# A change to a kernel

A Trainium2 kernel in Tile for eight cores. Each change is traced through the code before it is run; then its result is given, and at the end why.

## The inputs

From the reference program:

~~~python
kernel_name = 'mk_prb_d2_jaxref_r8_00fd4c'
~~~

The reference program's inputs, by name, type and shape, before any split over the cores:

~~~text
L0_attn_query: bfloat16 [2, 512, 256]
L0_attn_w_q: bfloat16 [256, 2048]
L0_attn_b_q: bfloat16 [2048]
L0_attn_w_k: bfloat16 [256, 2048]
L0_attn_b_k: bfloat16 [2048]
L0_attn_w_v: bfloat16 [256, 2048]
L0_attn_b_v: bfloat16 [2048]
L0_attn_w_o: bfloat16 [2048, 256]
L0_attn_b_o: bfloat16 [256]
L0_ffn_sim_matrix: bfloat16 [256, 32]
L0_ffn_gates: bfloat16 [32]
L0_ffn_w_q: bfloat16 [32, 64, 256]
L0_ffn_w_k: bfloat16 [32, 64, 256]
L0_ffn_w_v: bfloat16 [32, 64, 256]
L0_ffn_o_weights: bfloat16 [32, 64, 256]
L1_attn_Wq: bfloat16 [256, 256]
L1_attn_bq: bfloat16 [256]
L1_attn_Wk: bfloat16 [256, 256]
L1_attn_bk: bfloat16 [256]
L1_attn_Wv: bfloat16 [256, 256]
L1_attn_bv: bfloat16 [256]
L1_attn_Wo: bfloat16 [256, 256]
L1_attn_bo: bfloat16 [256]
L1_ffn_gate_weight: bfloat16 [8, 256]
L1_ffn_gate_up_proj: bfloat16 [8, 1024, 256]
L1_ffn_down_proj: bfloat16 [8, 256, 512]
~~~

## The kernel

This version passes the check below. Parts that the changes do not touch are left out, as marked.

~~~python
import math
from contextlib import ExitStack
import ml_dtypes
import numpy as np
import concourse.bass as bass
import concourse.tile as tile
from concourse import mybir
from concourse.libnrt import (
    PhysicalAddress,
    get_dma_mask_from_physical,
    logical_to_physical_core_id,
)
BF = mybir.dt.bfloat16
F32 = mybir.dt.float32
U32 = mybir.dt.uint32
POOL = mybir.EngineType.Pool
ALU = mybir.AluOpType
ACTF = mybir.ActivationFunctionType
AX = mybir.AxisListType
NEG = -1e30
C8 = ("core_a", "core_b", "hbm")
C4 = ("core_b", "hbm")
# ... lines 23 to 35 left out
def _peers(arm):
    base = arm.logical - arm.logical % 8
    res = []
    for r in range(8):
        ph = logical_to_physical_core_id(base + r, arm.node_id_4)
        res.append((PhysicalAddress.from_phys(ph), get_dma_mask_from_physical(arm.pa.phys, ph)))
    return res
def _pick(masks, per):
    taken = 0
    res = [0] * len(masks)
    for k in sorted(range(len(masks)), key=lambda i: bin(masks[i]).count("1")):
        free = [e for e in range(16) if (masks[k] >> e) & 1 and not (taken >> e) & 1][:per]
        assert len(free) == per, (masks, per)
        res[k] = sum(1 << e for e in free)
        taken |= res[k]
    return res
def _consts():
# ... lines 53 to 63 left out
    iota8 = np.tile(np.arange(8, dtype=np.float32)[None, :], (128, 1))
# ... lines 65 to 73 left out
    for _ in range(3):
# ... lines 75 to 92 left out
def kernel(tc, ins, outs):
    nc = tc.nc
    PE, ACT, DVE, GP, SP = nc.tensor, nc.scalar, nc.vector, nc.gpsimd, nc.sync
    ET = mybir.EngineType
    I = ins
# ... lines 98 to 105 left out
    with (
        tc.sbuf_pool(name="sb", bufs=1) as sb,
        tc.sbuf_pool(name="wk", bufs=3) as wk,
        tc.psum_pool(name="psA", bufs=3) as psA,
        tc.psum_pool(name="psB", bufs=2) as psB,
        tc.psum_pool(name="psC", bufs=3) as psC,
        tc.manual_schedule(engines={ET.PE, ET.Activation, ET.DVE, ET.Pool, ET.SP}),
    ):
        def T(shape, dt, name):
            return sb.tile(shape, dt, name=name)
        def two(shape, dt, name):
            return [T(shape, dt, name + "ab"[k]) for k in range(2)]
        recv1 = two([128, 2, 256], BF, "recv1")
        XT = two([128, 8, 2, 64], BF, "XT")
# ... lines 120 to 140 left out
        simb = T([128, 2, 32], BF, "simb")
# ... lines 142 to 147 left out
        fv = T([128, 16, 256], BF, "fv")
        SP.dma_start(out=fv[:], in_=I["L0_ffn_w_v"].rearrange("e (s h) c -> (e s) h c", s=4))
        fo = T([128, 16, 256], BF, "fo")
# ... lines 151 to 176 left out
        qkv = qk_d[:, 0, :].rearrange("p (g n c) -> p g n c", g=4, n=4)
# ... lines 178 to 182 left out
        jdv = DVE.partition_id() % 4
# ... lines 184 to 209 left out
        xnT = T([128, 2, 512], BF, "xnT")
        def ln0_stats(hf):
            for t in (2 * hf, 2 * hf + 1):
                st = wk.tile([128, 6], F32, name="bnst")
                DVE.bn_stats(out=st[:], in_=xt[:, t, :])
                DVE.bn_aggr(out=mv0[:, t, :], in_=st[:])
            ve = T([128, 2], F32, "ve0%d" % hf)
            DVE.tensor_scalar(out=ve[:], in0=mv0[:, 2 * hf:2 * hf + 2, 1], scalar1=1e-5, scalar2=None, op0=ALU.add)
            GP.tensor_tensor(out=rs0[:, 2 * hf:2 * hf + 2], in0=ve[:], in1=mh[:], op=ALU.pow)
        def ln0_norm(hf):
            for t in (2 * hf, 2 * hf + 1):
                DVE.tensor_scalar(out=xnb[:, t, :], in0=xt[:, t, :], scalar1=mv0[:, t, 0:1], scalar2=rs0[:, t:t + 1], op0=ALU.subtract, op1=ALU.mult)
        def ln0_T(hf):
            pt = psB.tile([128, 2, 256], BF, name="tpb", tag="b")
            for a in range(2):
                for t in range(2):
                    PE.transpose(pt[:, a, t * 128:(t + 1) * 128], xnb[:, 2 * hf + t, a * 128:(a + 1) * 128], ident)
            DVE.tensor_copy(out=xnT[:, :, 256 * hf:256 * hf + 256], in_=pt[:])
        bT = T([128, 12], F32, "bT")
        bqs = T([128, 4], F32, "bqs")
        def bias0():
            pb = psC.tile([128, 12], BF, name="pbias", tag="c")
            PE.transpose(pb[:], brow[:], ident[0:12, 0:12])
            DVE.tensor_copy(out=bT[:], in_=pb[:])
            DVE.tensor_scalar(out=bqs[:], in0=bT[:, 0:4], scalar1=SC0, scalar2=None, op0=ALU.mult)
        qT = T([128, 4, 512], BF, "qT")
        kT = T([128, 4, 512], BF, "kT")
        vv = T([128, 4, 4, 129], BF, "vv")
        GP.memset(vv[:, :, :, 128:129], 1.0)
        def qk_proj(h, hf):
            c0 = 256 * hf
            pq = psA.tile([128, 512], F32, name="pq", tag="a")
            for k, nm in enumerate("qk"):
                for a in range(2):
                    PE.matmul(pq[:, 256 * k:256 * k + 256], lhsT=wsb[nm][:, a, h * 128:(h + 1) * 128], rhs=xnT[:, a, c0:c0 + 256], start=a == 0, stop=a == 1)
            ACT.activation(out=qT[:, h, c0:c0 + 256], in_=pq[:, 0:256], func=ACTF.Identity, bias=bqs[:, h:h + 1], scale=SC0)
            ACT.activation(out=kT[:, h, c0:c0 + 256], in_=pq[:, 256:512], func=ACTF.Identity, bias=bT[:, 4 + h:5 + h])
        def v_proj(t):
            pv = psA.tile([128, 512], F32, name="pv", tag="a")
            for a in range(2):
                PE.matmul(pv[:], lhsT=xnT[:, a, t * 128:(t + 1) * 128], rhs=wsb["v"][:, a, :], start=a == 0, stop=a == 1)
            dst, src = vv[:, t, :, 0:128], pv[:].rearrange("p (h d) -> p h d", h=4)
            if t % 2:
                ACT.copy(out=dst, in_=src)
            else:
                DVE.tensor_copy(out=dst, in_=src)
        OT = two([128, 4, 256], BF, "OT")
        class Unit:
            def mx(self):
                self.nm = wk.tile([128, 1], F32, name="nm", bufs=6)
                DVE.tensor_reduce(out=self.nm[:], in_=self.S[:, 0:self.N], axis=AX.X, op=ALU.max, negate=True)
            def e(self):
                N = self.N
                self.P = wk.tile([128, 512], BF, name="P", bufs=5)
                ACT.activation(out=self.P[:, 0:N], in_=self.S[:, 0:N], func=ACTF.Exp, bias=self.nm[:])
            def t1(self):
                N, pp, eng = self.N, self.pp, self.ev
                self.PT = wk.tile([128, 512], BF, name="PT", bufs=4)
                if eng:
                    ACT.copy(out=self.PT[:, 0:N], in_=pp[:, 0:N])
                else:
                    DVE.tensor_copy(out=self.PT[:, 0:N], in_=pp[:, 0:N])
        pos = {}
        class U0(Unit):
            ev = 0
            def __init__(self, h, n):
                self.h, self.n, self.N = h, n, 128 * (n + 1)
            def s(self):
                h, n, N = self.h, self.n, self.N
                self.S = psA.tile([128, 512], F32, name="S", tag="a")
                PE.matmul(self.S[:, 0:N], lhsT=qT[:, h, n * 128:(n + 1) * 128], rhs=kT[:, h, 0:N], start=True, stop=True)
                PE.matmul(self.S[:, N - 128:N], lhsT=ident, rhs=maskd, start=False, stop=True, skip_group_check=True)
            def t0(self):
                pp = psB.tile([128, 512], BF, name="pp", tag="b")
                for kb in range(self.n + 1):
                    PE.transpose(pp[:, kb * 128:(kb + 1) * 128], self.P[:, kb * 128:(kb + 1) * 128], ident)
                self.pp = pp
            def p(self):
                h, n = self.h, self.n
                n2 = n % 2
                if n2 == 0:
                    pos[0] = psC.tile([128, 2, 129], F32, name="po", tag="c")
# ... lines 292 to 294 left out
                if n2:
                    rr = wk.tile([128, 2], F32, name="rr")
                    DVE.reciprocal(out=rr[:], in_=po[:, :, 128])
                    self.O = wk.tile([128, 2, 128], BF, name="On", bufs=3)
                    for k in range(2):
                        ACT.activation(out=self.O[:, k, :], in_=po[:, k, 0:128], func=ACTF.Copy, scale=rr[:, k:k + 1])
            def q(self):
                h, n = self.h, self.n
                if n % 2:
                    pt = psB.tile([128, 2, 128], BF, name="pot", tag="b")
                    for k in range(2):
                        PE.transpose(pt[:, k, :], self.O[:, k, :], ident)
                    dst = OT[n // 2][:, h, :].rearrange("p (j n i) -> p n j i", n=2, j=4)
                    src = pt[:].rearrange("p n (j i) -> p n j i", j=4)
                    if h % 2:
                        ACT.activation(out=dst, in_=src, func=ACTF.Identity, bias=bT[:, 8 + h:9 + h])
                    else:
                        DVE.tensor_scalar(out=dst, in0=src, scalar1=bT[:, 8 + h:9 + h], scalar2=None, op0=ALU.add)
        wvd = T([128, 2, 64], BF, "wvd")
        wodT = T([128, 2, 64], BF, "wodT")
        wod = T([64, 256], BF, "wod")
        cT = T([64, 128], BF, "cT")
        def gating():
            rsp = T([128, 4, 2], BF, "rsp")
            DVE.tensor_copy(out=rsp[:, :, 0], in_=rs0[:])
            DVE.tensor_tensor(out=rsp[:, :, 1], in0=rs0[:], in1=rsp[:, :, 0], op=ALU.subtract)
            mr = T([128, 4], F32, "mr")
            DVE.tensor_tensor(out=mr[:], in0=rs0[:], in1=mv0[:, :, 0], op=ALU.mult)
            mrp = T([128, 4, 2], BF, "mrp")
            DVE.tensor_copy(out=mrp[:, :, 0], in_=mr[:])
            DVE.tensor_tensor(out=mrp[:, :, 1], in0=mr[:], in1=mrp[:, :, 0], op=ALU.subtract)
            ps = psC.tile([128, 3, 2], F32, name="psr", tag="c")
            for a in range(2):
                for t in range(4):
                    PE.matmul(ps[:, a, :], lhsT=xt[:, t, a * 128:(a + 1) * 128], rhs=rsp[:, t, :], start=t == 0, stop=t == 3)
            for t in range(4):
                PE.matmul(ps[:, 2, :], lhsT=onesb[:], rhs=mrp[:, t, :], start=t == 0, stop=t == 3)
            yield
            sm = T([128, 2, 33], F32, "sm")
            simf = T([128, 2, 32], F32, "simf")
            GP.tensor_copy(out=simf[:], in_=simb[:])
            DVE.tensor_tensor(out=sm[:, :, 0:32], in0=simb[:], in1=simb[:], op=ALU.mult)
            s3 = T([128, 3], F32, "s3")
            DVE.tensor_reduce(out=s3[:], in_=ps[:], axis=AX.X, op=ALU.add)
            sr = T([128, 2], F32, "sr")
            DVE.tensor_scalar(out=sr[:], in0=s3[:, 0:2], scalar1=s3[:, 2:3], scalar2=None, op0=ALU.subtract)
            DVE.tensor_tensor(out=sm[:, :, 32], in0=sr[:], in1=sr[:], op=ALU.mult)
            srb = T([128, 2, 128], F32, "srb")
            for a in range(2):
                DVE.tensor_scalar(out=srb[:, a, :], in0=onesf[:], scalar1=sr[:, a:a + 1], scalar2=None, op0=ALU.mult)
            pn = psC.tile([128, 72], F32, name="pn", tag="c")
            for a in range(2):
                PE.matmul(pn[0:33, 64:65], lhsT=sm[:, a, :], rhs=onesf[:, 0:1], start=a == 0, stop=a == 1)
            for a in range(2):
                PE.matmul(pn[:, 0:32], lhsT=srb[:, a, :], rhs=simf[:, a, :], start=a == 0, stop=a == 1)
            yield
            nrm = T([33, 1], F32, "nrm")
# ... lines 352 to 354 left out
            rn = T([33, 1], F32, "rn")
            GP.tensor_tensor(out=rn[:], in0=nrm[:], in1=mh[0:33, 0:1], op=ALU.pow)
            yield
            th = T([128, 32], F32, "th")
            ACT.activation(out=th[:], in_=gatb[:], func=ACTF.Tanh, scale=0.5)
            dg = T([33, 33], F32, "dg")
            DVE.tensor_scalar(out=dg[:], in0=id33, scalar1=rn[:], scalar2=None, op0=ALU.mult)
            pr = psC.tile([128, 33], F32, name="prn", tag="c")
            PE.matmul(pr[:], lhsT=onesf[0:33, :], rhs=dg[:], start=True, stop=True)
            yield
            DVE.tensor_scalar(out=th[:], in0=th[:], scalar1=0.5, scalar2=0.5, op0=ALU.mult, op1=ALU.add)
            rnb = T([128, 33], F32, "rnb")
            DVE.tensor_copy(out=rnb[:], in_=pr[:])
# ... lines 368 to 371 left out
            nM = T([128, 1], F32, "nM")
            DVE.tensor_reduce(out=nM[:], in_=gr[:], axis=AX.X, op=ALU.max, negate=True)
            mk = T([128, 32], F32, "mk")
            DVE.tensor_scalar(out=mk[:], in0=lg[:], scalar1=0.0, scalar2=None, op0=ALU.is_gt)
            er = T([128, 32], F32, "er")
            ACT.activation(out=er[:], in_=gr[:], func=ACTF.Exp, bias=nM[:])
            yield
            act = T([128, 1], F32, "act")
            DVE.tensor_reduce(out=act[:], in_=mk[:], axis=AX.X, op=ALU.max)
            ina = T([128, 1], F32, "ina")
            DVE.tensor_scalar(out=ina[:], in0=act[:], scalar1=-1.0, scalar2=1.0, op0=ALU.mult, op1=ALU.add)
# ... lines 383 to 388 left out
            ce = T([128, 32], F32, "ce")
            DVE.scalar_tensor_tensor(out=ce[:], in0=lg[:], scalar=lc[:], in1=tri, op0=ALU.is_equal, op1=ALU.mult)
            DVE.tensor_tensor(out=cg[:], in0=cg[:], in1=ce[:], op=ALU.add)
            gc = T([128, 1], F32, "gc")
            DVE.tensor_scalar(out=gc[:], in0=lc[:], scalar1=0.0, scalar2=None, op0=ALU.max)
            ec = T([128, 1], F32, "ec")
            ACT.activation(out=ec[:], in_=gc[:], func=ACTF.Exp, bias=nM[:])
            yield
            rank = T([128, 1], F32, "rank")
            DVE.tensor_reduce(out=rank[:], in_=cg[:], axis=AX.X, op=ALU.add)
            fb = T([128, 1], F32, "fb")
            DVE.scalar_tensor_tensor(out=fb[:], in0=rank[:], scalar=16.0, in1=ina[:], op0=ALU.is_lt, op1=ALU.mult)
# ... lines 401 to 406 left out
            DVE.reciprocal(out=dn[:], in_=dn[:])
            DVE.scalar_tensor_tensor(out=ec[:], in0=ec[:], scalar=mc[:], in1=dn[:], op0=ALU.mult, op1=ALU.mult)
            R = T([128, 4], BF, "R")
            DVE.tensor_scalar(out=R[:], in0=rm, scalar1=ec[:], scalar2=None, op0=ALU.mult)
            yield
            for src, dst in ((fv, wvd), (fo, wodT)):
                pw = psC.tile([128, 2, 16, 4], F32, name="pw", tag="c")
                for a in range(2):
                    for h in range(16):
                        PE.matmul(pw[:, a, h, :], lhsT=src[:, h, a * 128:(a + 1) * 128], rhs=R[:], start=True, stop=True)
                DVE.tensor_copy(out=dst[:].rearrange("p a f -> p (a f)"), in_=pw[:].rearrange("p a h s -> p (a h s)"))
                yield
            pz = psC.tile([64, 256], BF, name="pz", tag="c")
            for a in range(2):
                PE.transpose(pz[:, a * 128:(a + 1) * 128], wodT[:, a, :], ident)
            DVE.tensor_copy(out=wod[:], in_=pz[:])
            xoT = T([128, 2, 4, 32], BF, "xoT")
            for a in range(2):
                DVE.tensor_copy(
                    out=xoT[:, a, :, :],
                    in_=xnT[:, a, :].rearrange("p (n j i) -> p n j i", n=4, j=4)[:, :, bass.ds(jdv, 1), :].rearrange("p n o i -> p n (o i)"),
                )
            pc = psC.tile([64, 128], F32, name="pc", tag="c")
            for a in range(2):
                PE.matmul(pc[:], lhsT=wvd[:, a, :], rhs=xoT[:, a, :, :].rearrange("p n i -> p (n i)"), start=a == 0, stop=a == 1)
            DVE.tensor_copy(out=cT[:], in_=pc[:])
            yield
        guT = T([128, 2, 1024], BF, "guT")
        dpT = T([128, 4, 256], BF, "dpT")
        gwT = T([128, 2, 8], BF, "gwT")
        bT1 = T([64, 12], F32, "bT1")
        def ffn_prep():
            pgw = psC.tile([128, 32], BF, name="pgw", tag="c")
            for a in range(2):
                PE.transpose(pgw[:, 8 * a:8 * a + 8], gw[:, a * 128:(a + 1) * 128], ident[0:8, 0:8])
            PE.transpose(pgw[0:64, 16:28], brow1[:], ident[0:12, 0:12])
            DVE.tensor_copy(out=gwT[:].rearrange("p a e -> p (a e)"), in_=pgw[:, 0:16])
            DVE.tensor_copy(out=bT1[:], in_=pgw[0:64, 16:28])
            yield
            for a in range(2):
                for hh in range(2):
                    pt = psC.tile([128, 512], BF, name="ptw", tag="c")
                    for t in range(4):
                        PE.transpose(pt[:, t * 128:(t + 1) * 128], gu[:, 4 * hh + t, a * 128:(a + 1) * 128], ident)
                    DVE.tensor_copy(out=guT[:, a, 512 * hh:512 * hh + 512], in_=pt[:])
                    yield
            for t2 in range(2):
                pt = psC.tile([128, 2, 256], BF, name="ptw", tag="c")
                for t in range(2):
                    for a in range(2):
                        PE.transpose(pt[:, t, a * 128:(a + 1) * 128], dpw[:, a, (2 * t2 + t) * 128:(2 * t2 + t + 1) * 128], ident)
                ACT.activation(out=dpT[:, 2 * t2:2 * t2 + 2, :], in_=pt[:], func=ACTF.Copy, scale=0.5)
                yield
        part = two([128, 2, 256], BF, "part")
        xT1 = two([128, 2, 64], BF, "xT1")
# ... lines 462 to 466 left out
        fin = two([64, 256], BF, "fin")
# ... lines 468 to 471 left out
        stack = ExitStack()
        def open_collective():
            nonlocal cc, s1, s2, skv, s3, s4
            GP.memset(recv4[0][:], 0)
            GP.memset(recv4[1][:], 0)
            cc = stack.enter_context(tc.collective(
                replica_groups=[list(range(8))],
                shared_outs=[t[:] for t in (*recv1, *XT, *recvK, *recvV, *recv3, *recv4)],
                sems=10,
            ))
            s1, s2, skv, s3, s4 = (cc.sems[2 * k:2 * k + 2] for k in range(5))
        def arms():
            for arm in tc.SwitchCoreId([POOL], n=256):
                yield arm.logical % 8, _peers(arm)
        def xfer(peer, mask, sem, pieces):
            d = lambda ap: bass.Dst(ap, rid=peer.rid, pnc=peer.pnc, write_sem=sem.sem)
            if len(pieces) == 1:
                return bass.RemoteDMATransfer(dma_engine_mask=mask, srcs=[pieces[0][0]], dsts=[d(pieces[0][1])], alu_op=0)
            return bass.RemoteDMATransfer(dma_engine_mask=mask, pieces=[([s], [d(t)]) for s, t in pieces], alu_op=0)
        def out_proj(hf):
            pp = psC.tile([128, 2, 256], F32, name="ppart", tag="c")
            for jp in range(2):
                for h in range(4):
                    PE.matmul(pp[:, jp, :], lhsT=OT[hf][:, h, jp * 128:(jp + 1) * 128], rhs=wo[:, h, :], start=h == 0, stop=h == 3)
            ACT.copy(out=part[hf][:], in_=pp[:])
            for me, pr in arms():
                b, m = me - me % 4, me % 4
                ms = _pick([pr[b + k][1] for k in range(4)], 4)
                cc.remote_dma_fused([
                    xfer(pr[b + k][0], ms[k], s1[hf],
                         [(part[hf][64 * (k % 2):64 * (k % 2) + 64, k // 2, :], recv1[hf][64 * (m % 2):64 * (m % 2) + 64, m // 2, :])])
                    for k in range(4)])
            cc.wait_inc(s1[hf], 16, acquire=[recv1[hf][:]])
        def token_chain(hf):
            px = psC.tile([64, 256], F32, name="px", tag="c")
            PE.matmul(px[:], lhsT=onesb[0:1, 0:64], rhs=bo[:, 0, :], start=True, stop=False)
            PE.matmul(px[:], lhsT=cT[:, 64 * hf:64 * hf + 64], rhs=wod[:], start=False, stop=False)
            for r in range(2):
                PE.matmul(px[:], lhsT=id2, rhs=recv1[hf][:, r, :], start=False, stop=r == 1)
            DVE.tensor_tensor(out=x1[hf][:], in0=px[:], in1=xo[hf][:], op=ALU.add)
            st = wk.tile([64, 6], F32, name="bnst1")
            DVE.bn_stats(out=st[:], in_=x1[hf][:])
            mv = T([64, 2], F32, "mv1%d" % hf)
            DVE.bn_aggr(out=mv[:], in_=st[:])
            ve = T([64, 1], F32, "ve1%d" % hf)
            DVE.tensor_scalar(out=ve[:], in0=mv[:, 1:2], scalar1=1e-5, scalar2=None, op0=ALU.add)
            rs = T([64, 1], F32, "rs1%d" % hf)
            GP.tensor_tensor(out=rs[:], in0=ve[:], in1=mh[0:64, 0:1], op=ALU.pow)
            yield
            xh = wk.tile([64, 256], BF, name="xh", bufs=2)
            DVE.tensor_scalar(out=xh[:], in0=x1[hf][:], scalar1=mv[:, 0:1], scalar2=rs[:], op0=ALU.subtract, op1=ALU.mult)
            pt = psC.tile([128, 2, 64], BF, name="pt1", tag="c")
            for a in range(2):
                PE.transpose(pt[:, a, :], xh[:, a * 128:(a + 1) * 128], ident[0:64, 0:64])
            DVE.tensor_copy(out=xT1[hf][:], in_=pt[:])
            xTd = wk.tile([128, 2, 2, 64], BF, name="xTd", bufs=2)
            ACT.copy(out=xTd[:], in_=pt[:].unsqueeze(2).to_broadcast([128, 2, 2, 64]))
            for me, pr in arms():
                ms = _pick([pr[k][1] for k in range(8)], 2)
                cc.remote_dma_fused([xfer(pr[k][0], ms[k], s2[hf], [(xT1[hf][:], XT[hf][:, me, :, :])]) for k in range(8)])
            cc.wait_inc(s2[hf], 16, acquire=[XT[hf][:]])
            pk = psC.tile([128, 4, 64], F32, name="pk1", tag="c")
            for g in range(4):
                for a in range(2):
                    PE.matmul(pk[:, g, :], lhsT=w1k[:, a, g * 64:g * 64 + 128], rhs=xT1[hf][:, a, :], start=a == 0, stop=a == 1)
            pv = psC.tile([64, 256], F32, name="pv1", tag="c")
            for a in range(2):
                PE.matmul(pv[:], lhsT=xT1[hf][:, a, :], rhs=w1v[:, a, :], start=a == 0, stop=a == 1)
            ACT.copy(out=V1[hf][:, :, 0:64], in_=pv[:].rearrange("p (g d) -> p g d", g=4))
            DVE.tensor_tensor(
                out=K1[hf][:], in0=pk[0:64, :, :], in1=bT1[:, 4:8].unsqueeze(2).to_broadcast([64, 4, 64]), op=ALU.add)
            for me, pr in arms():
                b, m = me - me % 4, me % 4
# ... lines 545 to 549 left out
                    for k in range(4)])
            cc.wait_inc(skv[hf], 16, acquire=[recvK[hf][:], recvV[hf][:]])
            yield
            pq = psC.tile([128, 4, 64], F32, name="pq1", tag="c")
            for g in range(4):
                for a in range(2):
                    PE.matmul(pq[:, g, :], lhsT=w1q[:, a, g * 64:g * 64 + 128], rhs=xT1[hf][:, a, :], start=a == 0, stop=a == 1)
            Q1 = wk.tile([64, 4, 64], BF, name="Q1", bufs=2)
            DVE.tensor_tensor(out=Q1[:], in0=pq[0:64, :, :], in1=bT1[:, 0:4].unsqueeze(2).to_broadcast([64, 4, 64]), op=ALU.add)
            for g in range(4):
                (DVE if g < 2 else GP).tensor_tensor(
                    out=Qz[hf][0:64, g, :].rearrange("p (n h i) -> p n h i", n=2, h=4),
                    in0=Q1[:, g, :].rearrange("p (n i) -> p n i", n=2).unsqueeze(2).to_broadcast([64, 2, 4, 32]),
                    in1=blk4.unsqueeze(1).unsqueeze(3).to_broadcast([64, 2, 4, 32]), op=ALU.mult)
            xf = wk.tile([64, 256], F32, name="xf", bufs=2)
            GP.tensor_scalar(out=xf[:], in0=x1[hf][:], scalar1=mv[:, 0:1], scalar2=rs[:], op0=ALU.subtract, op1=ALU.mult)
            xl = wk.tile([64, 256], BF, name="xl", bufs=2)
            GP.tensor_tensor(out=xl[:], in0=xf[:], in1=xh[:], op=ALU.subtract)
            yield
            yield
            pt2 = psC.tile([128, 2, 64], BF, name="pt2", tag="c")
            for a in range(2):
                PE.transpose(pt2[:, a, :], xl[:, a * 128:(a + 1) * 128], ident[0:64, 0:64])
            xTl = wk.tile([128, 2, 2, 64], BF, name="xTl", bufs=2)
            DVE.tensor_copy(out=xTl[:], in_=pt2[:].unsqueeze(2).to_broadcast([128, 2, 2, 64]))
            yield
            pr_ = psC.tile([128, 8], F32, name="prt", tag="c")
            for k, src in enumerate((xTd, xTl)):
                for a in range(2):
                    PE.matmul(pr_[:], lhsT=src[:, a, :, :].rearrange("p d t -> p (d t)"), rhs=gwT[:, a, :], start=k == 0 and a == 0, stop=k == 1 and a == 1)
            nm = lambda s: s + str(hf)
            lr = T([128, 8], F32, nm("lr"))
            DVE.tensor_copy(out=lr[:], in_=pr_[:])
            mx = T([128, 8], F32, nm("mx"))
            DVE.max(out=mx[:], in_=lr[:])
            ix = T([128, 8], U32, nm("ix"))
            DVE.max_index(out=ix[:], in_max=mx[:], in_values=lr[:])
            ixf = T([128, 2], F32, nm("ixf"))
            DVE.tensor_copy(out=ixf[:], in_=ix[:, 0:2])
            dl = T([128, 1], F32, nm("dl"))
            DVE.tensor_tensor(out=dl[:], in0=mx[:, 1:2], in1=mx[:, 0:1], op=ALU.subtract)
            e2 = T([128, 1], F32, nm("e2"))
            ACT.activation(out=e2[:], in_=dl[:], func=ACTF.Exp)
            yield
            ww = T([128, 2], F32, nm("ww"))
# ... lines 595 to 611 left out
        def ffn1(hf):
            hT = wk.tile([128, 4, 512], BF, name="hT", bufs=2)
            for it in range(4):
                pgt = psA.tile([128, 512], F32, name="pgt", tag="a")
                for a in range(2):
                    PE.matmul(pgt[:], lhsT=guT[:, a, it * 128:(it + 1) * 128], rhs=XT[hf][:, :, a, :], start=a == 0, stop=a == 1)
                put = psC.tile([128, 512], F32, name="put", tag="c")
                for a in range(2):
                    PE.matmul(put[:], lhsT=guT[:, a, 512 + it * 128:512 + (it + 1) * 128], rhs=XT[hf][:, :, a, :], start=a == 0, stop=a == 1)
                th = wk.tile([128, 512], BF, name="th", bufs=3)
                ACT.activation(out=th[:], in_=pgt[:], func=ACTF.Tanh, scale=0.5)
                sg = wk.tile([128, 512], BF, name="sg", bufs=3)
                DVE.scalar_tensor_tensor(out=sg[:], in0=th[:], scalar=1.0, in1=pgt[:], op0=ALU.add, op1=ALU.mult)
                DVE.tensor_tensor(out=hT[:, it, :], in0=put[:], in1=sg[:], op=ALU.mult)
                yield
            for rp in range(2):
                py = psC.tile([128, 2, 256], F32, name="py", tag="c")
                for r in range(2):
                    for it in range(4):
                        PE.matmul(py[:, r, :], lhsT=hT[:, it, (2 * rp + r) * 128:(2 * rp + r + 1) * 128], rhs=dpT[:, it, :], start=it == 0, stop=it == 3)
                ACT.copy(out=ysend[hf][:, 2 * rp:2 * rp + 2, :], in_=py[:])
                if rp == 0:
                    yield
            for me, pr in arms():
                ms = _pick([pr[k][1] for k in range(8)], 2)
                cc.remote_dma_fused([
                    xfer(pr[k][0], ms[k], s3[hf],
                         [(ysend[hf][64 * (k % 2):64 * (k % 2) + 64, k // 2, :], recv3[hf][64 * (me % 2):64 * (me % 2) + 64, me // 2, :])])
                    for k in range(8)])
            cc.wait_inc(s3[hf], 16, acquire=[recv3[hf][:]])
            yield
        class U1(Unit):
            @property
            def ev(self):
                return self.n % 2
            def __init__(self, g, n):
                self.g, self.n, self.N = g, n, 128 * (n + 1)
            def s(self):
                g, n, N = self.g, self.n, self.N
                hf, n2 = n // 2, n % 2
                self.S = psA.tile([128, 512], F32, name="S1", tag="a")
                for k in range(hf + 1):
                    c1 = 256 if k < hf else N
                    PE.matmul(
                        self.S[:, 256 * k:c1].rearrange("p (n r i) -> p n r i", r=4, i=32),
                        lhsT=Qz[hf][:, g, n2 * 128:(n2 + 1) * 128],
                        rhs=recvK[k][:, :, g, 0:(c1 - 256 * k) // 4].rearrange("p r (n i) -> p n r i", i=32),
                        start=True, stop=True)
                PE.matmul(self.S[:, N - 128:N], lhsT=ident, rhs=mask1[:], start=False, stop=True, skip_group_check=True)
            def t0(self):
                pp = psB.tile([128, 512], BF, name="pp1", tag="b")
                for kb in range(self.n + 1):
                    PE.transpose(pp[:, kb * 128:(kb + 1) * 128], self.P[:, kb * 128:(kb + 1) * 128], ident)
                self.pp = pp
            def p(self):
                g, n = self.g, self.n
                hf, n2 = n // 2, n % 2
                if n2 == 0:
                    pos[4] = psC.tile([128, 2, 65], F32, name="po1", tag="c")
# ... lines 671 to 673 left out
                if n2:
                    rr = wk.tile([128, 2], F32, name="rr1")
                    DVE.reciprocal(out=rr[:], in_=po[:, :, 64])
                    self.O = wk.tile([128, 2, 64], BF, name="Om")
                    for k in range(2):
                        DVE.scalar_tensor_tensor(out=self.O[:, k, :], in0=po[:, k, 0:64], scalar=rr[:, k:k + 1], in1=hmk, op0=ALU.mult, op1=ALU.mult)
            def q(self):
                g, n = self.g, self.n
                if n % 2:
                    pcm = psB.tile([64, 64], F32, name="pcm", tag="b")
                    for k in range(2):
                        PE.matmul(pcm[:, 32 * k:32 * k + 32], lhsT=self.O[:, k, :], rhs=id32, start=True, stop=True)
                    ACT.activation(out=OTc[n // 2][:, g, :], in_=pcm[:], func=ACTF.Identity, bias=bT1[:, 8 + g:9 + g])
        def final(hf):
            pf = psC.tile([64, 256], F32, name="pf", tag="c")
            PE.matmul(pf[:], lhsT=onesb[0:1, 0:64], rhs=bo[:, 1, :], start=True, stop=False)
            for e in range(4):
                PE.matmul(pf[:], lhsT=Dw[hf][:, e, :], rhs=recv3[hf][:, e, :], start=False, stop=False)
            for g in range(4):
                PE.matmul(pf[:], lhsT=OTc[hf][:, g, :], rhs=wo1[:, g, :], start=False, stop=g == 3)
            DVE.tensor_tensor(out=fin[hf][:], in0=pf[:], in1=x1[hf][:], op=ALU.add)
            for me, pr in arms():
                cc.remote_dma_fused([xfer(pr[0][0], pr[0][1], s4[hf], [(fin[hf][:, :], recv4[hf][:, me, :])])])
                if me == 0:
                    cc.wait_inc(s4[hf], 96, acquire=[recv4[hf][:]])
            for n in range(2):
                for a in range(2):
                    SP.dma_start(
                        out=out[a].rearrange("(n j i) c -> n i j c", n=4, j=4)[2 * hf + n],
                        in_=recv4[hf][32 * n:32 * n + 32, 4 * a:4 * a + 4, :])
        ln0_stats(0)
        ln0_norm(0)
        ln0_T(0)
        bias0()
        qk_proj(0, 0)
        ln0_stats(1)
        qk_proj(1, 0)
        units = [U0(h, n) for h in range(4) for n in (0, 1)] + [U0(h, n) for h in range(4) for n in (2, 3)]
        units += [None] * 4
        units += [U1(g, n) for g in range(4) for n in (0, 1)] + [U1(g, n) for g in range(4) for n in (2, 3)]
        tasks = []
        def call(f, *a):
            def g():
                f(*a)
                yield
            return g()
        def qkv_rest():
            v_proj(0)
            ln0_norm(1)
            yield
            ln0_T(1)
            qk_proj(2, 0)
            yield
            v_proj(1)
            yield
            qk_proj(3, 0)
            yield
            v_proj(2)
            yield
            qk_proj(0, 1)
            yield
            v_proj(3)
            yield
            for h in (1, 2, 3):
                qk_proj(h, 1)
                yield
        at = {
            0: [("qkv", ())],
            1: [("gating", ())],
            6: [("open", ())],
            8: [("prep", ())],
            12: [("op", (0,))],
            15: [("tok", (0,))],
            18: [("ffn", (0,))],
            21: [("op", (1,))],
            24: [("tok", (1,))],
            28: [("ffn", (1,))],
            33: [("fin", (0,))],
            40: [("fin", (1,))],
        }
        L = len(units)
        total = L + 5
        def stage(k, nm):
            if 0 <= k < L and units[k] is not None:
                getattr(units[k], nm)()
        r = 0
        while r < total or tasks or r <= max(at):
            stage(r - 3, "t0")
            stage(r, "s")
            stage(r - 1, "mx")
            stage(r - 1, "e")
            stage(r - 3, "t1")
            stage(r - 4, "p")
            stage(r - 5, "q")
            for f, a in at.get(r, ()):
                fn = dict(qkv=qkv_rest, gating=gating, prep=ffn_prep, op=out_proj, tok=token_chain, ffn=ffn1, fin=final, open=open_collective)[f]
                if f in ("op", "fin", "open"):
                    tasks.append(call(fn, *a))
                else:
                    tasks.append(fn(*a))
            for t in list(tasks):
                try:
                    next(t)
                except StopIteration:
                    tasks.remove(t)
            r += 1
        stack.close()
~~~

## The check

Each version is built for the chip and then run in the instruction-level simulator with its race detector on. The run must end, and the outputs must be finite and agree with the reference within bounds. A version can fail by a data race, a semaphore race, a deadlock, NaN or inf, wrong values, a read of memory that it has not written, or a refusal by the build. The simulator fills memory that was never written with NaN and refuses most reads of bytes that still belong to an earlier tile. Tile gives a tile its slot at its first write; tiles of one tag take their slots in the order in which the code first writes them, while other ready work may be reordered; a deadlock over slots is found when the kernel is built.

## Change 1, to the kernel above

~~~diff
--- before.py
+++ after.py
@@ -106,9 +106,9 @@
     with (
         tc.sbuf_pool(name="sb", bufs=1) as sb,
         tc.sbuf_pool(name="wk", bufs=3) as wk,
-        tc.psum_pool(name="psA", bufs=3) as psA,
+        tc.psum_pool(name="psA", bufs=2) as psA,
         tc.psum_pool(name="psB", bufs=2) as psB,
-        tc.psum_pool(name="psC", bufs=3) as psC,
+        tc.psum_pool(name="psC", bufs=4) as psC,
         tc.manual_schedule(engines={ET.PE, ET.Activation, ET.DVE, ET.Pool, ET.SP}),
     ):
         def T(shape, dt, name):
@@ -238,21 +238,25 @@
         GP.memset(vv[:, :, :, 128:129], 1.0)
         def qk_proj(h, hf):
             c0 = 256 * hf
-            pq = psA.tile([128, 512], F32, name="pq", tag="a")
+            pq = psC.tile([128, 512], F32, name="pq", tag="c")
             for k, nm in enumerate("qk"):
                 for a in range(2):
                     PE.matmul(pq[:, 256 * k:256 * k + 256], lhsT=wsb[nm][:, a, h * 128:(h + 1) * 128], rhs=xnT[:, a, c0:c0 + 256], start=a == 0, stop=a == 1)
+            yield
             ACT.activation(out=qT[:, h, c0:c0 + 256], in_=pq[:, 0:256], func=ACTF.Identity, bias=bqs[:, h:h + 1], scale=SC0)
-            ACT.activation(out=kT[:, h, c0:c0 + 256], in_=pq[:, 256:512], func=ACTF.Identity, bias=bT[:, 4 + h:5 + h])
+            DVE.tensor_scalar(out=kT[:, h, c0:c0 + 256], in0=pq[:, 256:512], scalar1=bT[:, 4 + h:5 + h], scalar2=None, op0=ALU.add)
+            yield
         def v_proj(t):
-            pv = psA.tile([128, 512], F32, name="pv", tag="a")
+            pv = psC.tile([128, 512], F32, name="pv", tag="c")
             for a in range(2):
                 PE.matmul(pv[:], lhsT=xnT[:, a, t * 128:(t + 1) * 128], rhs=wsb["v"][:, a, :], start=a == 0, stop=a == 1)
+            yield
             dst, src = vv[:, t, :, 0:128], pv[:].rearrange("p (h d) -> p h d", h=4)
             if t % 2:
                 ACT.copy(out=dst, in_=src)
             else:
                 DVE.tensor_copy(out=dst, in_=src)
+            yield
         OT = two([128, 4, 256], BF, "OT")
         class Unit:
             def mx(self):
@@ -315,6 +319,7 @@
         wod = T([64, 256], BF, "wod")
         cT = T([64, 128], BF, "cT")
         def gating():
+            yield
             rsp = T([128, 4, 2], BF, "rsp")
             DVE.tensor_copy(out=rsp[:, :, 0], in_=rs0[:])
             DVE.tensor_tensor(out=rsp[:, :, 1], in0=rs0[:], in1=rsp[:, :, 0], op=ALU.subtract)
@@ -323,6 +328,11 @@
             mrp = T([128, 4, 2], BF, "mrp")
             DVE.tensor_copy(out=mrp[:, :, 0], in_=mr[:])
             DVE.tensor_tensor(out=mrp[:, :, 1], in0=mr[:], in1=mrp[:, :, 0], op=ALU.subtract)
+            sm = T([128, 2, 33], F32, "sm")
+            simf = T([128, 2, 32], F32, "simf")
+            GP.tensor_copy(out=simf[:], in_=simb[:])
+            DVE.tensor_tensor(out=sm[:, :, 0:32], in0=simb[:], in1=simb[:], op=ALU.mult)
+            yield
             ps = psC.tile([128, 3, 2], F32, name="psr", tag="c")
             for a in range(2):
                 for t in range(4):
@@ -330,10 +340,6 @@
             for t in range(4):
                 PE.matmul(ps[:, 2, :], lhsT=onesb[:], rhs=mrp[:, t, :], start=t == 0, stop=t == 3)
             yield
-            sm = T([128, 2, 33], F32, "sm")
-            simf = T([128, 2, 32], F32, "simf")
-            GP.tensor_copy(out=simf[:], in_=simb[:])
-            DVE.tensor_tensor(out=sm[:, :, 0:32], in0=simb[:], in1=simb[:], op=ALU.mult)
             s3 = T([128, 3], F32, "s3")
             DVE.tensor_reduce(out=s3[:], in_=ps[:], axis=AX.X, op=ALU.add)
             sr = T([128, 2], F32, "sr")
@@ -342,6 +348,7 @@
             srb = T([128, 2, 128], F32, "srb")
             for a in range(2):
                 DVE.tensor_scalar(out=srb[:, a, :], in0=onesf[:], scalar1=sr[:, a:a + 1], scalar2=None, op0=ALU.mult)
+            yield
             pn = psC.tile([128, 72], F32, name="pn", tag="c")
             for a in range(2):
                 PE.matmul(pn[0:33, 64:65], lhsT=sm[:, a, :], rhs=onesf[:, 0:1], start=a == 0, stop=a == 1)
@@ -356,9 +363,11 @@
             GP.tensor_tensor(out=rn[:], in0=nrm[:], in1=mh[0:33, 0:1], op=ALU.pow)
             yield
             th = T([128, 32], F32, "th")
+            yield
             ACT.activation(out=th[:], in_=gatb[:], func=ACTF.Tanh, scale=0.5)
             dg = T([33, 33], F32, "dg")
             DVE.tensor_scalar(out=dg[:], in0=id33, scalar1=rn[:], scalar2=None, op0=ALU.mult)
+            yield
             pr = psC.tile([128, 33], F32, name="prn", tag="c")
             PE.matmul(pr[:], lhsT=onesf[0:33, :], rhs=dg[:], start=True, stop=True)
             yield
@@ -373,6 +382,7 @@
             DVE.tensor_reduce(out=nM[:], in_=gr[:], axis=AX.X, op=ALU.max, negate=True)
             mk = T([128, 32], F32, "mk")
             DVE.tensor_scalar(out=mk[:], in0=lg[:], scalar1=0.0, scalar2=None, op0=ALU.is_gt)
+            yield
             er = T([128, 32], F32, "er")
             ACT.activation(out=er[:], in_=gr[:], func=ACTF.Exp, bias=nM[:])
             yield
@@ -391,6 +401,7 @@
             DVE.tensor_tensor(out=cg[:], in0=cg[:], in1=ce[:], op=ALU.add)
             gc = T([128, 1], F32, "gc")
             DVE.tensor_scalar(out=gc[:], in0=lc[:], scalar1=0.0, scalar2=None, op0=ALU.max)
+            yield
             ec = T([128, 1], F32, "ec")
             ACT.activation(out=ec[:], in_=gc[:], func=ACTF.Exp, bias=nM[:])
             yield
@@ -409,26 +420,31 @@
             R = T([128, 4], BF, "R")
             DVE.tensor_scalar(out=R[:], in0=rm, scalar1=ec[:], scalar2=None, op0=ALU.mult)
             yield
-            for src, dst in ((fv, wvd), (fo, wodT)):
+            xoT = T([128, 2, 4, 32], BF, "xoT")
+            for k, (src, dst) in enumerate(((fv, wvd), (fo, wodT))):
                 pw = psC.tile([128, 2, 16, 4], F32, name="pw", tag="c")
                 for a in range(2):
                     for h in range(16):
                         PE.matmul(pw[:, a, h, :], lhsT=src[:, h, a * 128:(a + 1) * 128], rhs=R[:], start=True, stop=True)
+                    yield
+                    if a == 0:
+                        DVE.tensor_copy(
+                            out=xoT[:, k, :, :],
+                            in_=xnT[:, k, :].rearrange("p (n j i) -> p n j i", n=4, j=4)[:, :, bass.ds(jdv, 1), :].rearrange("p n o i -> p n (o i)"),
+                        )
+                        yield
                 DVE.tensor_copy(out=dst[:].rearrange("p a f -> p (a f)"), in_=pw[:].rearrange("p a h s -> p (a h s)"))
                 yield
             pz = psC.tile([64, 256], BF, name="pz", tag="c")
             for a in range(2):
                 PE.transpose(pz[:, a * 128:(a + 1) * 128], wodT[:, a, :], ident)
+            yield
             DVE.tensor_copy(out=wod[:], in_=pz[:])
-            xoT = T([128, 2, 4, 32], BF, "xoT")
-            for a in range(2):
-                DVE.tensor_copy(
-                    out=xoT[:, a, :, :],
-                    in_=xnT[:, a, :].rearrange("p (n j i) -> p n j i", n=4, j=4)[:, :, bass.ds(jdv, 1), :].rearrange("p n o i -> p n (o i)"),
-                )
+            yield
             pc = psC.tile([64, 128], F32, name="pc", tag="c")
             for a in range(2):
                 PE.matmul(pc[:], lhsT=wvd[:, a, :], rhs=xoT[:, a, :, :].rearrange("p n i -> p (n i)"), start=a == 0, stop=a == 1)
+            yield
             DVE.tensor_copy(out=cT[:], in_=pc[:])
             yield
         guT = T([128, 2, 1024], BF, "guT")
@@ -440,6 +456,7 @@
             for a in range(2):
                 PE.transpose(pgw[:, 8 * a:8 * a + 8], gw[:, a * 128:(a + 1) * 128], ident[0:8, 0:8])
             PE.transpose(pgw[0:64, 16:28], brow1[:], ident[0:12, 0:12])
+            yield
             DVE.tensor_copy(out=gwT[:].rearrange("p a e -> p (a e)"), in_=pgw[:, 0:16])
             DVE.tensor_copy(out=bT1[:], in_=pgw[0:64, 16:28])
             yield
@@ -448,6 +465,7 @@
                     pt = psC.tile([128, 512], BF, name="ptw", tag="c")
                     for t in range(4):
                         PE.transpose(pt[:, t * 128:(t + 1) * 128], gu[:, 4 * hh + t, a * 128:(a + 1) * 128], ident)
+                    yield
                     DVE.tensor_copy(out=guT[:, a, 512 * hh:512 * hh + 512], in_=pt[:])
                     yield
             for t2 in range(2):
@@ -455,6 +473,7 @@
                 for t in range(2):
                     for a in range(2):
                         PE.transpose(pt[:, t, a * 128:(a + 1) * 128], dpw[:, a, (2 * t2 + t) * 128:(2 * t2 + t + 1) * 128], ident)
+                yield
                 ACT.activation(out=dpT[:, 2 * t2:2 * t2 + 2, :], in_=pt[:], func=ACTF.Copy, scale=0.5)
                 yield
         part = two([128, 2, 256], BF, "part")
@@ -493,6 +512,7 @@
             for jp in range(2):
                 for h in range(4):
                     PE.matmul(pp[:, jp, :], lhsT=OT[hf][:, h, jp * 128:(jp + 1) * 128], rhs=wo[:, h, :], start=h == 0, stop=h == 3)
+            yield
             ACT.copy(out=part[hf][:], in_=pp[:])
             for me, pr in arms():
                 b, m = me - me % 4, me % 4
@@ -502,12 +522,14 @@
                          [(part[hf][64 * (k % 2):64 * (k % 2) + 64, k // 2, :], recv1[hf][64 * (m % 2):64 * (m % 2) + 64, m // 2, :])])
                     for k in range(4)])
             cc.wait_inc(s1[hf], 16, acquire=[recv1[hf][:]])
-        def token_chain(hf):
+            yield
+        def token_chain(hf, quick):
             px = psC.tile([64, 256], F32, name="px", tag="c")
             PE.matmul(px[:], lhsT=onesb[0:1, 0:64], rhs=bo[:, 0, :], start=True, stop=False)
             PE.matmul(px[:], lhsT=cT[:, 64 * hf:64 * hf + 64], rhs=wod[:], start=False, stop=False)
             for r in range(2):
                 PE.matmul(px[:], lhsT=id2, rhs=recv1[hf][:, r, :], start=False, stop=r == 1)
+            yield
             DVE.tensor_tensor(out=x1[hf][:], in0=px[:], in1=xo[hf][:], op=ALU.add)
             st = wk.tile([64, 6], F32, name="bnst1")
             DVE.bn_stats(out=st[:], in_=x1[hf][:])
@@ -517,12 +539,16 @@
             DVE.tensor_scalar(out=ve[:], in0=mv[:, 1:2], scalar1=1e-5, scalar2=None, op0=ALU.add)
             rs = T([64, 1], F32, "rs1%d" % hf)
             GP.tensor_tensor(out=rs[:], in0=ve[:], in1=mh[0:64, 0:1], op=ALU.pow)
-            yield
+            if not quick:
+                yield
+                yield
             xh = wk.tile([64, 256], BF, name="xh", bufs=2)
             DVE.tensor_scalar(out=xh[:], in0=x1[hf][:], scalar1=mv[:, 0:1], scalar2=rs[:], op0=ALU.subtract, op1=ALU.mult)
+            yield
             pt = psC.tile([128, 2, 64], BF, name="pt1", tag="c")
             for a in range(2):
                 PE.transpose(pt[:, a, :], xh[:, a * 128:(a + 1) * 128], ident[0:64, 0:64])
+            yield
             DVE.tensor_copy(out=xT1[hf][:], in_=pt[:])
             xTd = wk.tile([128, 2, 2, 64], BF, name="xTd", bufs=2)
             ACT.copy(out=xTd[:], in_=pt[:].unsqueeze(2).to_broadcast([128, 2, 2, 64]))
@@ -530,6 +556,7 @@
                 ms = _pick([pr[k][1] for k in range(8)], 2)
                 cc.remote_dma_fused([xfer(pr[k][0], ms[k], s2[hf], [(xT1[hf][:], XT[hf][:, me, :, :])]) for k in range(8)])
             cc.wait_inc(s2[hf], 16, acquire=[XT[hf][:]])
+            yield
             pk = psC.tile([128, 4, 64], F32, name="pk1", tag="c")
             for g in range(4):
                 for a in range(2):
@@ -537,6 +564,7 @@
             pv = psC.tile([64, 256], F32, name="pv1", tag="c")
             for a in range(2):
                 PE.matmul(pv[:], lhsT=xT1[hf][:, a, :], rhs=w1v[:, a, :], start=a == 0, stop=a == 1)
+            yield
             ACT.copy(out=V1[hf][:, :, 0:64], in_=pv[:].rearrange("p (g d) -> p g d", g=4))
             DVE.tensor_tensor(
                 out=K1[hf][:], in0=pk[0:64, :, :], in1=bT1[:, 4:8].unsqueeze(2).to_broadcast([64, 4, 64]), op=ALU.add)
@@ -554,6 +582,7 @@
             for g in range(4):
                 for a in range(2):
                     PE.matmul(pq[:, g, :], lhsT=w1q[:, a, g * 64:g * 64 + 128], rhs=xT1[hf][:, a, :], start=a == 0, stop=a == 1)
+            yield
             Q1 = wk.tile([64, 4, 64], BF, name="Q1", bufs=2)
             DVE.tensor_tensor(out=Q1[:], in0=pq[0:64, :, :], in1=bT1[:, 0:4].unsqueeze(2).to_broadcast([64, 4, 64]), op=ALU.add)
             for g in range(4):
@@ -570,6 +599,7 @@
             pt2 = psC.tile([128, 2, 64], BF, name="pt2", tag="c")
             for a in range(2):
                 PE.transpose(pt2[:, a, :], xl[:, a * 128:(a + 1) * 128], ident[0:64, 0:64])
+            yield
             xTl = wk.tile([128, 2, 2, 64], BF, name="xTl", bufs=2)
             DVE.tensor_copy(out=xTl[:], in_=pt2[:].unsqueeze(2).to_broadcast([128, 2, 2, 64]))
             yield
@@ -577,6 +607,7 @@
             for k, src in enumerate((xTd, xTl)):
                 for a in range(2):
                     PE.matmul(pr_[:], lhsT=src[:, a, :, :].rearrange("p d t -> p (d t)"), rhs=gwT[:, a, :], start=k == 0 and a == 0, stop=k == 1 and a == 1)
+            yield
             nm = lambda s: s + str(hf)
             lr = T([128, 8], F32, nm("lr"))
             DVE.tensor_copy(out=lr[:], in_=pr_[:])
@@ -588,6 +619,7 @@
             DVE.tensor_copy(out=ixf[:], in_=ix[:, 0:2])
             dl = T([128, 1], F32, nm("dl"))
             DVE.tensor_tensor(out=dl[:], in0=mx[:, 1:2], in1=mx[:, 0:1], op=ALU.subtract)
+            yield
             e2 = T([128, 1], F32, nm("e2"))
             ACT.activation(out=e2[:], in_=dl[:], func=ACTF.Exp)
             yield
@@ -612,12 +644,13 @@
         def ffn1(hf):
             hT = wk.tile([128, 4, 512], BF, name="hT", bufs=2)
             for it in range(4):
-                pgt = psA.tile([128, 512], F32, name="pgt", tag="a")
+                pgt = psC.tile([128, 512], F32, name="pgt", tag="c")
                 for a in range(2):
                     PE.matmul(pgt[:], lhsT=guT[:, a, it * 128:(it + 1) * 128], rhs=XT[hf][:, :, a, :], start=a == 0, stop=a == 1)
                 put = psC.tile([128, 512], F32, name="put", tag="c")
                 for a in range(2):
                     PE.matmul(put[:], lhsT=guT[:, a, 512 + it * 128:512 + (it + 1) * 128], rhs=XT[hf][:, :, a, :], start=a == 0, stop=a == 1)
+                yield
                 th = wk.tile([128, 512], BF, name="th", bufs=3)
                 ACT.activation(out=th[:], in_=pgt[:], func=ACTF.Tanh, scale=0.5)
                 sg = wk.tile([128, 512], BF, name="sg", bufs=3)
@@ -629,6 +662,7 @@
                 for r in range(2):
                     for it in range(4):
                         PE.matmul(py[:, r, :], lhsT=hT[:, it, (2 * rp + r) * 128:(2 * rp + r + 1) * 128], rhs=dpT[:, it, :], start=it == 0, stop=it == 3)
+                yield
                 ACT.copy(out=ysend[hf][:, 2 * rp:2 * rp + 2, :], in_=py[:])
                 if rp == 0:
                     yield
@@ -691,6 +725,7 @@
                 PE.matmul(pf[:], lhsT=Dw[hf][:, e, :], rhs=recv3[hf][:, e, :], start=False, stop=False)
             for g in range(4):
                 PE.matmul(pf[:], lhsT=OTc[hf][:, g, :], rhs=wo1[:, g, :], start=False, stop=g == 3)
+            yield
             DVE.tensor_tensor(out=fin[hf][:], in0=pf[:], in1=x1[hf][:], op=ALU.add)
             for me, pr in arms():
                 cc.remote_dma_fused([xfer(pr[0][0], pr[0][1], s4[hf], [(fin[hf][:, :], recv4[hf][:, me, :])])])
@@ -701,15 +736,16 @@
                     SP.dma_start(
                         out=out[a].rearrange("(n j i) c -> n i j c", n=4, j=4)[2 * hf + n],
                         in_=recv4[hf][32 * n:32 * n + 32, 4 * a:4 * a + 4, :])
+            yield
         ln0_stats(0)
         ln0_norm(0)
         ln0_T(0)
         bias0()
-        qk_proj(0, 0)
+        for _ in qk_proj(0, 0):
+            pass
         ln0_stats(1)
-        qk_proj(1, 0)
         units = [U0(h, n) for h in range(4) for n in (0, 1)] + [U0(h, n) for h in range(4) for n in (2, 3)]
-        units += [None] * 4
+        units += [None] * 5
         units += [U1(g, n) for g in range(4) for n in (0, 1)] + [U1(g, n) for g in range(4) for n in (2, 3)]
         tasks = []
         def call(f, *a):
@@ -718,63 +754,55 @@
                 yield
             return g()
         def qkv_rest():
-            v_proj(0)
+            yield from qk_proj(1, 0)
             ln0_norm(1)
-            yield
+            yield from v_proj(0)
             ln0_T(1)
-            qk_proj(2, 0)
-            yield
-            v_proj(1)
-            yield
-            qk_proj(3, 0)
-            yield
-            v_proj(2)
-            yield
-            qk_proj(0, 1)
-            yield
-            v_proj(3)
-            yield
+            yield from qk_proj(2, 0)
+            yield from v_proj(1)
+            yield from qk_proj(3, 0)
+            yield from v_proj(2)
+            yield from qk_proj(0, 1)
+            yield from v_proj(3)
             for h in (1, 2, 3):
-                qk_proj(h, 1)
-                yield
+                yield from qk_proj(h, 1)
         at = {
-            0: [("qkv", ())],
-            1: [("gating", ())],
-            6: [("open", ())],
-            8: [("prep", ())],
+            0: [("qkv", ()), ("gating", ())],
+            5: [("open", ())],
+            7: [("prep", ())],
             12: [("op", (0,))],
-            15: [("tok", (0,))],
+            15: [("tok", (0, False))],
             18: [("ffn", (0,))],
-            21: [("op", (1,))],
-            24: [("tok", (1,))],
+            20: [("op", (1,))],
+            23: [("tok", (1, False))],
             28: [("ffn", (1,))],
             33: [("fin", (0,))],
-            40: [("fin", (1,))],
+            41: [("fin", (1,))],
         }
         L = len(units)
-        total = L + 5
+        total = L + 4
         def stage(k, nm):
             if 0 <= k < L and units[k] is not None:
                 getattr(units[k], nm)()
-        r = 0
-        while r < total or tasks or r <= max(at):
-            stage(r - 3, "t0")
-            stage(r, "s")
-            stage(r - 1, "mx")
-            stage(r - 1, "e")
-            stage(r - 3, "t1")
-            stage(r - 4, "p")
-            stage(r - 5, "q")
-            for f, a in at.get(r, ()):
-                fn = dict(qkv=qkv_rest, gating=gating, prep=ffn_prep, op=out_proj, tok=token_chain, ffn=ffn1, fin=final, open=open_collective)[f]
-                if f in ("op", "fin", "open"):
-                    tasks.append(call(fn, *a))
-                else:
-                    tasks.append(fn(*a))
+        def step():
             for t in list(tasks):
                 try:
                     next(t)
                 except StopIteration:
                     tasks.remove(t)
+        r = 0
+        while r < total or tasks or r <= max(at):
+            for f, a in at.get(r, ()):
+                fn = dict(qkv=qkv_rest, gating=gating, prep=ffn_prep, op=out_proj, tok=token_chain, ffn=ffn1, fin=final, open=open_collective)[f]
+                tasks.append(call(fn, *a) if f == "open" else fn(*a))
+            step()
+            stage(r - 1, "mx")
+            stage(r - 1, "e")
+            stage(r - 3, "p")
+            stage(r - 4, "q")
+            stage(r, "s")
+            stage(r - 2, "t0")
+            step()
+            stage(r - 2, "t1")
             r += 1
         stack.close()
~~~

### Trace

1. Hunks in order.
 - Pools: psA 3→2, psB stays 2, psC 3→4, so 8 PSUM banks.
 - `qk_proj`, `v_proj`: become generators; tiles move from tag "a" to tag "c"; the kT write moves from ACT to DVE.
 - `gating`: extra yields; `sm`/`simf` move earlier; the `xoT` copies move into the `pw` loop.
 - `ffn_prep`, `out_proj`, `token_chain`, `ffn1`, `final`: a yield between the PE writes of a PSUM tile and its readers. `pgt` moves to tag "c". `quick` is added to `token_chain`.
 - Main: five `None` units, a new `at` table, two `step()` calls per trip, and stages in the order mx, e, p(r-3), q(r-4), s, t0(r-2), step, t1(r-2).
 - Lines are left out in `_consts`, `final`, `gating`, `input_shard_spec` and `token_chain`; nothing is guessed about them.

2. Is PSUM space kept? 2+2+4 = 8 tiles. The largest is [128,512] F32, 2 KiB, one bank. The Trainium skill's PSUM page gives 8 banks of 2 KiB, so the pools fit exactly.

3. Is the new kT operand legal? `DVE.tensor_scalar(out=kT..., in0=pq[:, 256:512], scalar1=bT[:, 4 + h:5 + h]...)` has one PSUM tensor input, an F32 [P,1] scalar from SBUF, and a bf16 output in SBUF. The skill's limit of one PSUM tensor input for VectorE is met.

4. Unit stages for unit u: s at u, mx/e at u+1, t0/t1 at u+2, p at u+3, q at u+4. psA: `S` of u is read by e at the top of trip u+1, before s(u+1), so two slots do. psB: `pp` lives from t0 to t1 of one trip, with only the second step between them; `pot` and `tpb` are read at once. L = 16+5+16 = 37, and total = 41 lets q(36) run at r=40. That covers the last trip.

5. Do projections arrive before use? Call the two steps of a trip A and B. qkv: h1 at 0A/0B, v0 at 1A/1B, h2 at 2, v1 at 3, h3 at 4, v2 at 5, (0,1) at 6, v3 at 7, (1,1) at 8, (2,1) at 9, (3,1) at 10. Unit 2 (h1) has s at 2, unit 4 at 4, unit 6 at 6, unit 8 at 8, unit 10 at 10, unit 14 at 14; each follows its write. vv for t=0,1 is written by 1B and 3B; p(0) is at 3 and p(1) at 4. Unit 8's p is at 11, after v2 at 5B. `OT[0]` is finished by q(7) at 11, and `out_proj(0)` starts at 12A. No read comes before its writer.

6. Tag "c" has four slots, and manual_schedule names PE, ACT, DVE, Pool and SP, so those engines follow the written order. A `po` tile is opened by p of an even unit and receives more PE writes and its reads in p of the odd unit one trip later. Between these lie step B and the next step A. How many "c" tiles are live then?
 - r=4 A: po, pq, prn: 3.
 - r=7: pv3, pw, pgw, then po: 4. At 7B pv3 and pgw are read.
 - r=8 A: pw (still open), po, pq, ptw: 4. A slot comes from whatever is free, and pgw's is.
 - r=10 A: the same four kinds. r=12 A: po, pc, ptw, pp: 4.
 These trips fit, with nothing to spare.

7. Now `token_chain(0)`, started at r=15 with quick False.
 - 15A: px. 15B: x1 to rs, then the first yield under `if not quick`. 16A: the second.
 - 16B: xh. 17A: pt1. 17B: copies, sends and `cc.wait_inc(s2[hf], ...)`, then yield.
 - 18A: `pk` and `pv`, then the added yield. Their readers `ACT.copy(out=V1...)` and `DVE.tensor_tensor(out=K1...)` come at 18B.
 `ffn1(0)` is in `at[18]` and is appended after tok. At 18A it writes `pgt` and then `put`, both tag "c", and yields; its tanh and `sg` come at 18B.

8. Which `po` is open at 18A? Units 14 and 15 are U0(3,2) and U0(3,3). p(14) runs at r=17 after 17A and opens `pos[0]`. p(15) runs at r=18 after 18A. pt1 was read at 17B. So at 18A the four slots go to po, pk, pv and pgt, and `put` is a fifth live tile.

9. Can one of the four be released while PE stands at `put`'s first matmul?
 - po: needs p(15). Lines 292 to 294 are left out, but the printed `DVE.reciprocal(out=rr[:], in_=po[:, :, 128])` and the two ACT copies that end po's life are emitted in p(15). They consume both columns of po; the second column belongs to n=3, whose P·V product can only be issued by PE after t1(15), in p(15), behind `put` in PE order.
 - pk: its reader K1 is on DVE at 18B, behind that reciprocal.
 - pv: its reader V1 is on ACT at 18B, behind `ACT.activation(out=self.O[:, k, :], in_=po...)`, which needs rr and po.
 - pgt: its first reader is the tanh on ACT at 18B, behind the same activation; `sg` on DVE also needs that tanh.
 The circle is PE at put → a slot → K1/V1/tanh → reciprocal and O copies → p(15) on PE → put. units[16..20] are None, so no other stage work breaks it.

10. Does the order of tasks alter that? tok is the older entry in `tasks`, so pk and pv come first. The reverse order would still demand five tiles before p(15). A choice of free slot rather than rotation does not help either, as none is free.

11. Remaining places, briefly. 20B: pp, pgt, put, then pt2: 4, with po closed at 18. Second half: tok(1) reaches pk/pv at 26A, where U1's po of unit 21 closed at 25 and that of unit 23 opens only after 26A: 2 live. 28B: pgt, put, po, pt2: 4. 33A: a py, pf and the open po fit. Only 18A goes over.

12. `pw` split over two steps: each matmul has start=True and nothing accumulates, so clearing the bank's bits in between costs nothing. `xoT` reads xnT, complete since 2A. Values are not at risk there.

13. Weighing: operands, data order and capacity elsewhere hold. At r=18 five "c" tiles are needed out of four slots, and every release lies behind PE work that is itself behind the fifth tile. The build should report a slot deadlock. The one doubt is whether p(15) could be moved ahead of `put` on PE, which manual_schedule over all five engines speaks against.

Verdict before the run: it deadlocks (chance of passing: 10 in 100).

### Result

The version deadlocked.

~~~text
concourse.bass_interp.DeadlockException: Deadlock detected!
Tile put_1441 (needed by I-1442, InstMatmult from kernel.py::652) is waiting for a slot of tag 'c' of pool 'psC' (bufs=4); all of that tag's slots are held by pgt_1438, pk1_1425, po_1149, pv1_1434.
If the tiles on a line above must be live at the same time, raise bufs= for their tag or give some of them another tag.
Core 0, ins I-1443, InstMatmult from kernel.py::652 deadlocked waiting for instruction I-1442, InstMatmult from kernel.py::652 to start in instruction I-1443
Core 0, ins I-1444, InstMatmult from kernel.py::298 deadlocked waiting for instruction I-1443, InstMatmult from kernel.py::652 to start in instruction I-1444
Core 0, ins I-1445, InstMatmult from kernel.py::298 deadlocked waiting for instruction I-1444, InstMatmult from kernel.py::298 to start in instruction I-1445
Core 0, ins I-1446, InstMatmult from kernel.py::298 deadlocked waiting for instruction I-1445, InstMatmult from kernel.py::298 to start in instruction I-1446
Core 0, ins I-1449, InstReciprocal from kernel.py::301 deadlocked waiting for instruction I-1447, InstMatmult from kernel.py::298 to complete in instruction I-1449
Core 0, ins I-1451, InstActivation from kernel.py::304 deadlocked waiting for instruction I-1447, InstMatmult from kernel.py::298 to complete in instruction I-1451
Core 0, ins I-1451, InstActivation from kernel.py::304 deadlocked waiting for instruction I-1449, InstReciprocal from kernel.py::301 to complete in instruction I-1451
Core 0, ins I-1452, InstActivation from kernel.py::304 deadlocked waiting for instruction I-1447, InstMatmult from kernel.py::298 to complete in instruction I-1452
Core 0, ins I-1452, InstActivation from kernel.py::304 deadlocked waiting for instruction I-1449, Ins
~~~

## Trying a fix

Trace step 9 found this fault: put_1441, needed by I-1442 at line 652, lacks a slot while pgt_1438, pk1_1425, po_1149 and pv1_1434 hold all four; reciprocal I-1449 waits for I-1447 behind it. Starting ffn1(0) at trip 19 puts p(15) and both readers first.

~~~diff
--- before.py
+++ after.py
@@ -773,5 +773,5 @@
             12: [("op", (0,))],
             15: [("tok", (0, False))],
-            18: [("ffn", (0,))],
+            19: [("ffn", (0,))],
             20: [("op", (1,))],
             23: [("tok", (1, False))],
~~~

At 18A only po, pk and pv remain. At 19A pq, pgt and put make three; 20A has pgt, put and pp, and pt2 at 20B makes four of four. The py tiles move to 23A and 24A beside px or po, with ysend sent at 24B, well before final(0) at 33. The unprinted token_chain tail may hold PSUM tiles, but room remains there. A hidden later race is the main risk. Chance of passing: 82 in 100.

The patched version passed the check.

The run confirms that starting `ffn1(0)` one trip later cures the slot deadlock and that no second fault lay behind it in the check; the patched version was not run on a chip. It gives up the overlap of the first `pgt`/`put` pair with `pk` and `pv` at trip 18 and keeps every other line of the change. A `yield` between `pgt` and `put` in `ffn1` is another place, untested.

## Why change 1 failed

The message shows the first half of the rule: a first write waits until a slot of its tag is free; a slot frees only when its tile's last use, read or write, has finished. Before the change `pgt` took its slot from psA, and `pk` and `pv` were read in the same piece of `token_chain` that wrote them, so they never stayed unread across the start of another task's tiles.

On a chip. The build stops while the instructions are being ordered, so no program exists and nothing reaches a chip.

The trace in hindsight. No step that the verdict rests on is overturned. Steps 7 to 9 decided it, and the message shows their four holders and the waiter. Step 1's list of left-out lines is off: `final` is printed whole, while `p` of `U0`, `p` of `U1` and the body of `kernel` itself have lines left out. Step 9 took the P·V matmuls from those lines, and the message confirms them. The doubt in step 13 is settled too: the matmuls of p(15) wait in PE order. Step 6 says that its trips have nothing to spare, yet its own count of three at 4A leaves one slot free. It also assumes that the left-out gating lines hold no yield; the runs do not test that count by itself. The later trips of step 11 went through in the patched version, with the first `ffn1` one trip later: `pt2` at 20B is still the fourth tile, and 28B is unchanged.

To carry over. When a yield is put between a PSUM tile's writes and its readers, or a tile changes tag, count at each scheduler step every tile of that tag still unread, including accumulators left open across trips, and compare with bufs before the next first write. A full tag alone only makes that write wait; it deadlocks when every holder's last use is itself behind the waiting write, as here through `p(15)` in PE order.
